# A change to a kernel

A Trainium2 kernel in Tile for eight cores. Each change is traced through the code before it is run; then its result is given, and at the end why.

## The inputs

From the reference program:

~~~python
kernel_name = 'mk_early_fusion_d1_tok_img1024_r4_c20d71'
~~~

The reference program's inputs, by name, type and shape, before any split over the cores:

~~~text
x: bfloat16 [64, 3, 112, 112]
txt: bfloat16 [64, 32, 256]
L0_tok_W1: bfloat16 [768, 256]
L0_tok_b1: bfloat16 [256]
L0_tok_W2: bfloat16 [256, 256]
L0_tok_b2: bfloat16 [256]
L0_attn_w_attn: bfloat16 [768, 256]
L0_attn_w_proj: bfloat16 [256, 256]
L0_ffn_ln1_w: bfloat16 [256]
L0_ffn_ln1_b: bfloat16 [256]
L0_ffn_ln2_w: bfloat16 [256]
L0_ffn_ln2_b: bfloat16 [256]
L0_ffn_attn_gate_w: bfloat16 [256, 8]
L0_ffn_q_w: bfloat16 [8, 256, 128]
L0_ffn_q_b: bfloat16 [8, 128]
L0_ffn_k_w: bfloat16 [256, 128]
L0_ffn_k_b: bfloat16 [128]
L0_ffn_v_w: bfloat16 [256, 128]
L0_ffn_v_b: bfloat16 [128]
L0_ffn_o_w: bfloat16 [8, 128, 256]
L0_ffn_o_b: bfloat16 [8, 256]
L0_ffn_rel_table: bfloat16 [129, 128]
L0_ffn_ff_gate_w: bfloat16 [256, 16]
L0_ffn_ff_w1: bfloat16 [16, 256, 128]
L0_ffn_ff_b1: bfloat16 [16, 128]
L0_ffn_ff_w2: bfloat16 [16, 128, 256]
L0_ffn_ff_b2: bfloat16 [16, 256]
~~~

## The kernel

This version passes the check below.

~~~python
from contextlib import nullcontext
import concourse.bass as bass
import concourse.tile as tile
from concourse import bass_isa, mybir
from concourse.masks import make_identity
BF = mybir.dt.bfloat16
F32 = mybir.dt.float32
AF = mybir.ActivationFunctionType
ALU = mybir.AluOpType
AX = mybir.AxisListType
NI = 8
T = 81
NT = NI * T
D = 256
P = 108
NTILE = NT // P
EPS = 1e-5
SHIFT = 56.0
RC_LO, RC_HI = 1e-36, 1e33
NPE = (5, 10)
ACT_E = (6, 8, 10, 12, 14)
EORD = tuple(range(16))
LAG = 2
PEG = (0, 1, 2, 3)
AHEAD = {("consts", 1): -200}
GRP = (((0, 3),), ((0, 2), (2, 1)))
def input_shard_spec():
    return {
        "x": (("core_a", "core_b", "hbm"), None, None, None),
        "txt": (("core_a", "core_b", "hbm"), None, None),
    }
def kernel(tc: tile.TileContext, ins: dict, outs: list) -> None:
    nc = tc.nc
    out = outs[0]
    W = {k: v for k, v in ins.items()}
    with (
        tc.tile_pool(name="const", bufs=1) as cp,
        tc.tile_pool(name="work", bufs=2) as wp,
        tc.tile_pool(name="psa", bufs=1, space=bass.MemoryType.PSUM) as ppa,
        tc.tile_pool(name="ps2", bufs=2, space=bass.MemoryType.PSUM) as pp2,
        tc.tile_pool(name="ps1", bufs=2, space=bass.MemoryType.PSUM) as pp1,
    ):
        ecm = tc.tile_pool(name="early", bufs=1)
        ep = ecm.__enter__()
        def ps_acc():
            return ppa.tile([128, 1024], F32, name="acc")
        def ps_up():
            return pp2.tile([128, 512], F32, name="up")
        half_now = [1]
        def ps_one(shape, dt=F32):
            return pp1.tile(shape, dt, name="one%d" % half_now[0])
        xs = ep.tile([112, 3, 8, 112], BF, name="xs")
        xap = ins["x"][:, :, :, :].rearrange("b c (gq py) w -> b gq c (py w)", py=8)
        for c in range(3):
            nc.sync.dma_start(out=xs[:, c].rearrange("p a w -> p (a w)"), in_=xap[:, :, c, :])
        nc.scalar.preload_act_table_set("natural_log_exp_and_others")
        w1 = ep.tile([128, 6, D], BF, name="w1")
        nc.sync.dma_start(out=w1[:], in_=W["L0_tok_W1"][:, :].rearrange("(kc p) d -> p kc d", p=128))
        warm = ep.tile([128, 512], BF, name="warm")
        nc.vector.memset(warm[:], 0.0)
        ident = cp.tile([128, 128], BF, name="ident")
        make_identity(nc, ident[:])
        wps = ps_one([128, 512])
        c01 = cp.tile([T, 4, T], BF, name="c01")
        nc.gpsimd.memset(c01[:], 1.0)
        nc.gpsimd.affine_select(out=c01[:], in_=c01[:], pattern=[[0, 4], [1, T]], compare_op=ALU.is_ge, fill=0.0, base=0, channel_multiplier=-1)
        mneg = cp.tile([128, 4, T], BF, name="mneg")
        nc.gpsimd.memset(mneg[:], 0.0)
        nc.gpsimd.affine_select(out=mneg[:T], in_=mneg[:T], pattern=[[0, 4], [1, T]], compare_op=ALU.is_ge, fill=-30000.0, base=0, channel_multiplier=-1)
        kk = ep.tile([T, 1], F32, name="kk")
        nc.gpsimd.iota(kk[:], pattern=[[0, 1]], base=1 - T, channel_multiplier=1, allow_small_or_imprecise_dtypes=True)
        wk = cp.tile([T, 16], F32, name="wk")
        for hd in range(16):
            nc.gpsimd.memset(wk[:, hd:hd + 1], 2.0 ** (-0.5 * (hd + 1)))
        nc.vector.tensor_scalar_mul(wk[:], wk[:], kk[:])
        for k in range(7):
            nc.tensor.matmul(wps[:], warm[:, 0:128], warm[:], start=True, stop=True)
        HORD = [8 * m + 2 * r + par for r in range(4) for m in range(2) for par in range(2)]
        last = nc.scalar.activation(wk[:], wk[:], AF.Exp)
        with tc.issue_after(last.ins):
            tsilu = nc.scalar.preload_act_table_set("silu_and_others")
        vrow = ep.tile([34, 128], BF, name="vrow")
        o = 0
        VOFF = {}
        for nm, n in (("L0_ffn_ln1_w", 2), ("L0_ffn_ln1_b", 2), ("L0_ffn_ln2_w", 2),
                      ("L0_ffn_ln2_b", 2), ("L0_ffn_q_b", 8), ("L0_ffn_k_b", 1), ("L0_ffn_v_b", 1), ("L0_ffn_ff_b1", 16)):
            VOFF[nm] = (o, n)
            o += n
        def load_vec(eng, nm):
            o, n = VOFF[nm]
            a = W[nm]
            eng.dma_start(out=vrow[o:o + n, :], in_=a[:, :] if len(a.shape) == 2 else a[:].rearrange("(n p) -> n p", p=128))
        b1row = ep.tile([2, 128], BF, name="b1row")
        nc.sync.dma_start(out=b1row[:], in_=W["L0_tok_b1"][:].rearrange("(n p) -> n p", p=128))
        w2 = ep.tile([128, 2, D], BF, name="w2")
        nc.sync.dma_start(out=w2[:], in_=W["L0_tok_W2"][:, :].rearrange("(kc p) d -> p kc d", p=128))
        txt = ep.tile([128, 2, D], BF, name="txt")
        nc.sync.dma_start(out=txt[:], in_=ins["txt"][:, :, :].rearrange("(a b) t d -> (b t) a d", a=2))
        b2 = ep.tile([128, D], BF, name="b2")
        nc.vector.memset(b2[:], 0.0)
        nc.sync.dma_start(out=b2[0:1, :], in_=W["L0_tok_b2"][:].rearrange("(o d) -> o d", o=1))
        wa = ep.tile([128, 6, D], BF, name="wa")
        nc.sync.dma_start(out=wa[:], in_=W["L0_attn_w_attn"][:, :].rearrange("(oc p) c -> p oc c", p=128))
        wpn = ep.tile([128, 2, D], BF, name="wpn")
        nc.sync.dma_start(out=wpn[:], in_=W["L0_attn_w_proj"][:, :].rearrange("(oc p) c -> p oc c", p=128))
        for nm in VOFF:
            load_vec(nc.gpsimd, nm)
        kw = cp.tile([128, 2, 128], BF, name="kw")
        nc.sync.dma_start(out=kw[:], in_=W["L0_ffn_k_w"][:, :].rearrange("(c p) h -> p c h", p=128))
        vw = cp.tile([128, 2, 128], BF, name="vw")
        nc.sync.dma_start(out=vw[:], in_=W["L0_ffn_v_w"][:, :].rearrange("(c p) h -> p c h", p=128))
        rt = ep.tile([128, 2, 128], BF, name="rt")
        nc.sync.dma_start(out=rt[:, 0, :], in_=W["L0_ffn_rel_table"][0:128, :])
        nc.sync.dma_start(out=rt[0:1, 1, :], in_=W["L0_ffn_rel_table"][128:129, :])
        agw = cp.tile([128, 2, 8], BF, name="agw")
        nc.sync.dma_start(out=agw[:], in_=W["L0_ffn_attn_gate_w"][:, :].rearrange("(c p) h -> p c h", p=128))
        qw = cp.tile([128, 8, 2, 128], BF, name="qw")
        nc.sync.dma_start(out=qw[:].rearrange("p e c h -> p (e c) h"), in_=W["L0_ffn_q_w"][:, :, :].rearrange("e (c p) h -> p (e c) h", p=128))
        ow = cp.tile([128, 8, D], BF, name="ow")
        nc.sync.dma_start(out=ow[:], in_=W["L0_ffn_o_w"][:, :, :].rearrange("e h d -> h e d"))
        ob = cp.tile([8, D], BF, name="ob")
        nc.sync.dma_start(out=ob[:], in_=W["L0_ffn_o_b"][:, :])
        fgw = cp.tile([128, 2, 16], BF, name="fgw")
        nc.sync.dma_start(out=fgw[:], in_=W["L0_ffn_ff_gate_w"][:, :].rearrange("(c p) h -> p c h", p=128))
        fb2 = cp.tile([16, D], BF, name="fb2")
        nc.sync.dma_start(out=fb2[:], in_=W["L0_ffn_ff_b2"][:, :])
        fw1 = cp.tile([128, 16, 2, 128], BF, name="fw1")
        nc.sync.dma_start(out=fw1[:].rearrange("p e c h -> p (e c) h"), in_=W["L0_ffn_ff_w1"][:, :, :].rearrange("e (c p) h -> p (e c) h", p=128))
        fw2 = cp.tile([128, 16, D], BF, name="fw2")
        nc.sync.dma_start(out=fw2[:], in_=W["L0_ffn_ff_w2"][:, :, :].rearrange("e h d -> h e d"))
        eps_t = cp.tile([128, 1], F32, name="eps_t")
        nc.vector.memset(eps_t[:], EPS)
        eps2_t = cp.tile([128, 1], F32, name="eps2_t")
        nc.vector.memset(eps2_t[:], EPS * EPS)
        shift_t = cp.tile([128, 1], F32, name="shift_t")
        nc.vector.memset(shift_t[:], -SHIFT)
        ones = cp.tile([128, 1], BF, name="ones")
        nc.vector.memset(ones[:], 1.0)
        pm = cp.tile([128, 2], F32, name="pm")
        nc.vector.reduce_sum(
            pm[:].rearrange("p (a o) -> p a o", o=1),
            ident[:].rearrange("p (b a r) -> p a b r", a=2, r=16), axis=AX.XY)
        Sel = ep.tile([128, 4 * T], BF, name="Sel")
        nc.vector.memset(Sel[:], 0.0)
        for i in range(4):
            nc.vector.tensor_copy(Sel[32 * i:32 * i + 32, i * T + 49:(i + 1) * T], ident[32 * i:32 * i + 32, 32 * i:32 * i + 32])
        imask = ep.tile([128, 4, T], BF, name="imask")
        nc.vector.memset(imask[:], 0.0)
        nc.vector.memset(imask[0:1, :, 0:49], 1.0)
        nc.vector.tensor_scalar_mul(pm[:], pm[:], 0.25)
        pT = ep.tile([128, 3, 784], BF, name="pT")
        xr = ep.tile([112, 3, 7, 8, 16], BF, name="xr")
        for c in range(3):
            nc.vector.tensor_copy(xr[:, c], xs[:, c].rearrange("p py (gw px) -> p gw py px", gw=7))
            tp = (ps_up() if c < 2 else ps_acc())[:].bitcast(BF)[:, 0:784].rearrange("p (gw q) -> p gw q", q=112)
            for gw in range(7):
                nc.tensor.transpose(tp[:, gw, :], xr[:, c, gw, :, :].rearrange("p a b -> p (a b)"), ident[:112, :112])
            nc.vector.tensor_copy(pT[:, c], tp.rearrange("p gw q -> p (gw q)"))
        b1T = ep.tile([128, 2], F32, name="b1T")
        tp = ps_one([128, 2], BF)
        nc.tensor.transpose(tp[:], b1row[:], ident[:2, :2])
        nc.vector.tensor_copy(b1T[:], tp[:])
        sT = ep.tile([128, 2, NI, T], BF, name="sT")
        nc.gpsimd.memset(sT[:, :, :, 49:], 0.0)
        half_now[0] = 0
        tps = [ps_one([128, 392]), ps_one([128, 392])]
        half_now[0] = 1
        for kc in range(6):
            for dh in range(2):
                nc.tensor.matmul(tps[dh][:], w1[:, kc, dh * 128:(dh + 1) * 128],
                                 pT[:, kc // 2].rearrange("p (n f) -> p f n", f=2)[:, kc % 2], start=(kc == 0), stop=(kc == 5))
        for b in range(0, NI, 4):
            for dh in range(2):
                with tc.issue_after(tsilu.ins):
                    last = nc.scalar.activation(
                        sT[:, dh, b:b + 4, 0:49].rearrange("p b (gh gw) -> p b gh gw", gw=7),
                        tps[dh][:].rearrange("p (gw b gh) -> p b gh gw", gw=7, b=8)[:, b:b + 4],
                        AF.Silu, bias=b1T[:, dh:dh + 1],
                    )
        with tc.issue_after(last.ins):
            tload = nc.scalar.preload_act_table_set("natural_log_exp_and_others")
        vT = cp.tile([128, 34], F32, name="vT")
        tp = ps_one([128, 34], BF)
        nc.tensor.transpose(tp[:], vrow[:], ident[:34, :34])
        nc.vector.tensor_copy(vT[:], tp[:])
        def vec(nm, i=0):
            return vT[:, VOFF[nm][0] + i:VOFF[nm][0] + i + 1]
        waT = cp.tile([128, 2, 768], BF, name="waT")
        wpT = cp.tile([128, 2, D], BF, name="wpT")
        def weights(_):
            for c in range(2):
                tp = ps_one([128, 768], BF)
                for oc in range(6):
                    nc.tensor.transpose(tp[:, oc * 128:(oc + 1) * 128], wa[:, oc, c * 128:(c + 1) * 128], ident[:])
                nc.scalar.copy(waT[:, c, :], tp[:])
            yield
        def weights2(_):
            tp = ps_one([128, 2, D], BF)
            for c in range(2):
                for oc in range(2):
                    nc.tensor.transpose(tp[:, c, oc * 128:(oc + 1) * 128], wpn[:, oc, c * 128:(c + 1) * 128], ident[:])
            nc.vector.tensor_copy(wpT[:], tp[:])
            yield
        SC = 128.0 ** -0.5
        R = cp.tile([128, 161 + 47], BF, name="R")
        rbe = cp.tile([128, 2], F32, name="rbe")
        vb16 = cp.tile([128, 17], BF, name="vb16")
        nb1 = cp.tile([128, 16], F32, name="nb1")
        def prep(_):
            tp = ps_one([128, 2, 128], BF)
            nc.tensor.transpose(tp[:, 0, :], rt[:, 0, :], ident[:])
            nc.tensor.transpose(tp[:, 1, 0:1], rt[0:1, 1, :], ident[0:1, 0:1])
            nc.vector.tensor_scalar_mul(rbe[:, 0:1], tp[:, 0, 0:1], SC)
            nc.vector.tensor_scalar_mul(rbe[:, 1:2], tp[:, 1, 0:1], SC)
            nc.vector.tensor_scalar_mul(R[:, 16:144], tp[:, 0, :], SC)
            nc.gpsimd.tensor_copy(R[:, 0:16], rbe[:, 0:1].to_broadcast([128, 16]))
            nc.gpsimd.tensor_copy(R[:, 144:208], rbe[:, 1:2].to_broadcast([128, 64]))
            o1 = VOFF["L0_ffn_ff_b1"][0]
            nc.gpsimd.tensor_copy(vb16[:, 0:16], vT[:, o1:o1 + 16])
            nc.gpsimd.tensor_copy(vb16[:, 16:17], vec("L0_ffn_v_b"))
            for e in ACT_E:
                nc.gpsimd.memset(vb16[:, e:e + 1], 0.0)
            nc.gpsimd.tensor_scalar_mul(nb1[:], vT[:, o1:o1 + 16], -1.0)
            yield
        Cm = cp.tile([8, D], BF, name="Cm")
        C2 = cp.tile([16, D], BF, name="C2")
        def consts(_):
            ps = ps_one([128, 2, 24])
            for dc in range(2):
                dsl = slice(dc * 128, (dc + 1) * 128)
                for e in range(8):
                    nc.tensor.matmul(ps[:, dc, e:e + 1], ow[:, e, dsl], vb16[:, 16:17], start=True, stop=True)
                for e in range(16):
                    nc.tensor.matmul(ps[:, dc, 8 + e:9 + e], fw2[:, e, dsl], vb16[:, e:e + 1], start=True, stop=True)
            cs = wp.tile([128, 2, 24], BF, name="cs", bufs=1)
            nc.vector.tensor_copy(cs[:], ps[:])
            yield
            for n, o, dst, add in ((8, 0, Cm, ob), (16, 8, C2, fb2)):
                tp = ps_one([n, 2, 128], BF)
                for dc in range(2):
                    nc.tensor.transpose(tp[:, dc, :], cs[:, dc, o:o + n], ident[:])
                nc.vector.tensor_tensor(dst[:], tp[:].rearrange("p a b -> p (a b)"), add[:], ALU.add)
            yield
        sTf = sT[:].rearrange("p c b t -> p c (b t)")
        h = cp.tile([P, NTILE, D], F32, name="h")
        h1 = cp.tile([P, NTILE, D], F32, name="h1")
        xT = cp.tile([128, 2, NT], BF, name="xT")
        Qm = cp.tile([128, 2, 2, NT], BF, name="Qm")
        kT = cp.tile([128, 2, NT], BF, name="kT")
        Vx = cp.tile([T, NI, 16, 17], BF, name="Vx")
        nc.gpsimd.tensor_copy(Vx[:, :, :, 16], wk[:].rearrange("p (o h) -> p o h", o=1).to_broadcast([T, NI, 16]))
        yT = cp.tile([128, 2, NT], BF, name="yT")
        x1T = cp.tile([128, 2, NT], BF, name="x1T")
        qT = cp.tile([128, 8, NT], BF, name="qT")
        k2T = cp.tile([128, 2, 372], BF, name="k2T")
        nc.gpsimd.memset(k2T[:, :, 324:], 0.0)
        V2 = cp.tile([128, NI, 128], BF, name="V2")
        PT2s = [cp.tile([128, 32 * T + 47], BF, name="PT2%d" % a) for a in range(2)]
        fbfs = [cp.tile([128, 32], BF, name="fbf%d" % a) for a in range(2)]
        G2s = [cp.tile([128, 3, 16], BF, name="G2%d" % a) for a in range(2)]
        for t in (V2, *PT2s, *fbfs, *G2s):
            nc.gpsimd.memset(t[64:128], 0.0)
        PTall = [[cp.tile([T, 16 * T + 47], BF, name="PT%d%d" % (a, k)) for k in range(3)] for a in range(2)]
        for t in PTall[0] + PTall[1]:
            nc.gpsimd.memset(t[:, 16 * T:], 0.0)
        for t in PT2s:
            nc.gpsimd.memset(t[0:64, 32 * T:], 0.0)
        ctT = cp.tile([128, 8, NT], BF, name="ctT")
        gT = cp.tile([8, NT], BF, name="gT")
        x2 = cp.tile([P, NTILE, D], F32, name="x2")
        hx = cp.tile([P, NTILE, D], F32, name="hx")
        x2T = cp.tile([128, 2, NT], BF, name="x2T")
        g2T = cp.tile([16, NT], BF, name="g2T")
        fins = {0: cp.tile([P, 3 * D], BF, name="fin0"), 3: cp.tile([P, 2 * D + 2], BF, name="fin3"), 5: cp.tile([P, D], BF, name="fin5")}
        nc.gpsimd.memset(fins[3][:, 2 * D:], 0.0)
        def bcast(dst, row):
            nc.sync.dma_start(out=dst, in_=row.to_broadcast([128, row.shape[1]]))
        class Norm:
            def __init__(self, ha, nm, sc=1.0, bias=None):
                self.nm, self.sc, self.bias = nm, sc, bias or eps_t
                self.mv = wp.tile([P, 3, 2], F32, name="mv" + nm)
                self.rs = wp.tile([P, 3], F32, name="rs" + nm)
            def tile(self, jj, src):
                st = wp.tile([P, 6], F32, name="st" + self.nm)
                nc.vector.bn_stats(st[:], src)
                nc.vector.bn_aggr(self.mv[:, jj, :], st[:])
                rsqrt(self.rs[:, jj:jj + 1], self.mv[:, jj, 1:2], self.nm, self.sc, self.bias)
        def rsqrt(dst, var, nm, sc=1.0, bias=None):
            ln = wp.tile([P, dst.shape[1]], F32, name="ln" + nm)
            nc.scalar.activation(ln[:], var, AF.Ln, bias=(bias or eps_t)[:P, :], scale=sc)
            nc.scalar.activation(dst, ln[:], AF.Exp, scale=-0.5)
        def to_T(srct, ha, norm, dstT, w=None, b=None, nm=""):
            tp = ps_one([128, 2, 324], BF)
            for jj in range(3):
                xb = wp.tile([P, D], BF, name="xb")
                nc.vector.tensor_scalar(xb[:], srct[:, ha * 3 + jj, :], norm.mv[:, jj, 0:1], norm.rs[:, jj:jj + 1], ALU.subtract, ALU.mult)
                for c in range(2):
                    nc.tensor.transpose(tp[:, c, jj * P:(jj + 1) * P], xb[:, c * 128:(c + 1) * 128], ident[:P, :P])
            sl = slice(ha * 324, (ha + 1) * 324)
            if w is None:
                nc.vector.tensor_copy(dstT[:, :, sl], tp[:])
            else:
                nc.vector.tensor_scalar(dstT[:, 0, sl], tp[:, 0, :], vec(w, 0), vec(b, 0), ALU.mult, ALU.add)
                nc.scalar.activation(dstT[:, 1, sl], tp[:, 1, :], AF.Identity, bias=vec(b, 1), scale=vec(w, 1))
        norms = {}
        def tok_out(ha):
            norms[ha] = Norm(ha, "a")
            for jj in range(3):
                j = ha * 3 + jj
                ps = ps_one([P, D])
                tl = slice(jj * P, (jj + 1) * P)
                nc.tensor.matmul(ps[:], Sel[:, tl], txt[:, ha, :], start=True, stop=False)
                nc.tensor.matmul(ps[:], imask[:].rearrange("o i t -> o (i t)")[:, tl], b2[:], start=False, stop=False)
                for c in range(2):
                    nc.tensor.matmul(ps[:], sTf[:, c, j * P:(j + 1) * P], w2[:, c, :], start=False, stop=(c == 1))
                nc.scalar.copy(h[:, j, :], ps[:])
                norms[ha].tile(jj, ps[:])
                yield
        def attn_qkv(ha):
            to_T(h, ha, norms[ha], xT)
            yield
            sl = slice(ha * 324, (ha + 1) * 324)
            for m in range(2):
                ps = ps_one([128, 324])
                for c in range(2):
                    nc.tensor.matmul(ps[:], waT[:, c, m * 128:(m + 1) * 128], xT[:, c, sl], start=(c == 0), stop=(c == 1))
                nc.scalar.activation(Qm[:, m, 0, sl], ps[:], AF.Copy, scale=pm[:, 0:1])
                nc.vector.tensor_scalar_mul(Qm[:, m, 1, sl], ps[:], pm[:, 1:2])
                ps = ps_up()[:, 0:324] if ha == 0 else ps_one([128, 324])[:]
                for c in range(2):
                    nc.tensor.matmul(ps, waT[:, c, 256 + m * 128:256 + (m + 1) * 128], xT[:, c, sl], start=(c == 0), stop=(c == 1))
                nc.vector.tensor_copy(kT[:, m, sl], ps)
                yield
        def attn_core(ha, safe=False):
            PTs = {}
            def mask_s(S, r):
                if r in PEG:
                    nc.tensor.matmul(S, ident[:], mneg[:].rearrange("p a q -> p (a q)"), start=True, stop=False, skip_group_check=True)
            def mask(PT, r):
                if r in PEG:
                    return
                P4 = PT[:, r * 324:(r + 1) * 324]
                if r == 0:
                    nc.vector.tensor_tensor(P4, P4, c01[:].rearrange("p a q -> p (a q)"), ALU.mult)
                else:
                    P4 = P4.rearrange("p (a q) -> p a q", a=4)
                    nc.gpsimd.affine_select(out=P4, in_=P4, pattern=[[0, 4], [1, T]], compare_op=ALU.is_ge, fill=0.0, base=0, channel_multiplier=-1)
            def exp_bias(r, S, PT):
                for b in range(4):
                    hd = HORD[r * 4 + b]
                    nc.vector.scalar_tensor_tensor(Sf[:, b * T:(b + 1) * T], distm[:], 2.0 ** (-0.5 * (hd + 1)), S[:, b * T:(b + 1) * T],
                                                   ALU.mult, ALU.add)
                exp_safe(PT[:, r * 324:(r + 1) * 324], 324)
            def scores(ii):
                s0 = (ha * 4 + ii) * T
                PT = PTs[ii] = PTall[ha][ii % 3]
                Ss = {2: ps_up(), 3: ps_up()}
                for r in (2, 3):
                    mask_s(Ss[r][:, 0:324], r)
                for m in range(2):
                    for r in (2, 3):
                        nc.tensor.matmul(Ss[r][:T, m * 162:(m + 1) * 162], kT[32 * r:32 * r + 32, m, s0:s0 + T],
                                         Qm[32 * r:32 * r + 32, m, :, s0:s0 + T], start=r not in PEG, stop=r not in PEG or m == 1,
                                         skip_group_check=True)
                for r in (2, 3):
                    if safe:
                        exp_bias(r, Ss[r][:T, 0:324], PT)
                        continue
                    nc.scalar.activation(PT[:, r * 324:(r + 1) * 324], Ss[r][:T, 0:324], AF.Exp)
                    mask(PT, r)
                S2 = ps_acc()
                for r in range(2):
                    mask_s(S2[:, 512 * r:512 * r + 324], r)
                for m in range(2):
                    for r in range(2):
                        o = 512 * r + 162 * m
                        nc.tensor.matmul(S2[:T, o:o + 162], kT[32 * r:32 * r + 32, m, s0:s0 + T],
                                         Qm[32 * r:32 * r + 32, m, :, s0:s0 + T], start=r not in PEG, stop=r not in PEG or m == 1,
                                         skip_group_check=True)
                if safe:
                    for r in range(2):
                        exp_bias(r, S2[:T, 512 * r:512 * r + 324], PT)
                else:
                    nc.scalar.activation(PT[:, 0:648].rearrange("p (a b) -> p a b", a=2),
                                         S2[:T, :].rearrange("p (a b) -> p a b", a=2)[:, :, 0:324], AF.Exp)
                    for r in range(2):
                        mask(PT, r)
            yb = wp.tile([T, 4, 16, 16], BF, name="yb")
            def values(ii):
                i = ha * 4 + ii
                PT = PTs[ii]
                yps = ps_one([128, 16, 17])
                for idx, hd in enumerate(HORD):
                    nc.tensor.matmul(yps[:, hd, :], PT[:, idx * T:idx * T + 128], Vx[:, i, hd, :], start=True, stop=True)
                rc = rcA[:, i, :]
                nc.vector.reciprocal(rc, yps[:T, :, 16])
                nc.vector.tensor_tensor(yb[:, ii], yps[:T, :, 0:16], rc.rearrange("p (a o) -> p a o", o=1).to_broadcast([T, 16, 16]), ALU.mult)
            def vproj(i2):
                ps = ps_one([128, 2, D])
                i0 = ha * 4 + i2 * 2
                for ii in range(2):
                    for c in range(2):
                        nc.tensor.matmul(ps[:T, ii, :], xT[:, c, (i0 + ii) * T:(i0 + ii + 1) * T], waT[:, c, 512:768], start=(c == 0), stop=(c == 1))
                pv = ps[:T].rearrange("p i (hh d) -> p i hh d", d=16)
                if safe:
                    nc.scalar.copy(Vx[:, i0:i0 + 2, :, 0:16], pv)
                    nc.vector.memset(Vx[:, i0:i0 + 2, :, 16:17], 1.0)
                else:
                    nc.vector.tensor_tensor(Vx[:, i0:i0 + 2, :, 0:16], pv,
                                            wk[:].rearrange("p (o h e) -> p o h e", o=1, e=1).to_broadcast([T, 2, 16, 16]), ALU.mult)
            scores(0)
            yield
            for ii in range(4):
                if ii < 3:
                    scores(ii + 1)
                    yield
                if ii < 2:
                    vproj(ii)
                    yield
                values(ii)
                yield
            tp = ps_one([128, 2, 4, 82], BF)
            for ii in range(4):
                for c in range(2):
                    nc.tensor.transpose(tp[:, c, ii, 0:T], yb[:, ii].rearrange("p a b -> p (a b)")[:, c * 128:(c + 1) * 128], ident[:T, :T])
            sl = slice(ha * 324, (ha + 1) * 324)
            nc.scalar.copy(yT[:, :, sl].rearrange("p c (i t) -> p c i t", t=T), tp[:, :, :, 0:T])
            norms[ha] = Norm(ha, "b", 1.0 + EPS, eps2_t)
            for jj in range(3):
                j = ha * 3 + jj
                ps = ps_one([P, D])
                for c in range(2):
                    nc.tensor.matmul(ps[:], yT[:, c, j * P:(j + 1) * P], wpT[:, c, :], start=(c == 0), stop=(c == 1))
                nc.vector.tensor_tensor(h1[:, j, :], ps[:], h[:, j, :], ALU.add)
                norms[ha].tile(jj, h1[:, j, :])
            yield
        def topk_gates(lg, n, a, E_, G, nm):
            m8 = wp.tile([n, a, 8], F32, name="m8" + nm)
            for k in range(a):
                nc.vector.max(out=m8[:, k, :], in_=lg[:, k, :])
            d = wp.tile([n, a, E_], F32, name="d" + nm)
            nc.vector.tensor_tensor(d[:], lg, m8[:, :, 0:1].to_broadcast([n, a, E_]), ALU.subtract)
            nc.scalar.activation(d[:], d[:], AF.Exp)
            mk = wp.tile([n, a, E_], F32, name="mk" + nm)
            nc.vector.tensor_tensor(mk[:], lg, m8[:, :, 1:2].to_broadcast([n, a, E_]), ALU.is_ge)
            nc.vector.tensor_tensor(mk[:], mk[:], d[:], ALU.mult)
            s = wp.tile([n, a], F32, name="s" + nm)
            nc.vector.reduce_sum(s[:], mk[:], axis=AX.X)
            nc.vector.reciprocal(s[:], s[:])
            nc.vector.tensor_tensor(G, mk[:], s[:].rearrange("p (a o) -> p a o", o=1).to_broadcast([n, a, E_]), ALU.mult)
        Gs = {}
        def moa_qkv(ha):
            mv = norms[ha].mv
            to_T(h1, ha, norms[ha], x1T, "L0_ffn_ln1_w", "L0_ffn_ln1_b")
            r1 = wp.tile([P, 3], F32, name="r1")
            rsqrt(r1[:], mv[:, :, 1], "b1")
            for jj in range(3):
                j = ha * 3 + jj
                nc.gpsimd.tensor_scalar(x2[:, j, :], h1[:, j, :], mv[:, jj, 0:1], r1[:, jj:jj + 1], ALU.subtract, ALU.mult)
            yield
            sl = slice(ha * 324, (ha + 1) * 324)
            ps = ps_one([128, 324])
            for c in range(2):
                nc.tensor.matmul(ps[:], kw[:, c, :], x1T[:, c, sl], start=(c == 0), stop=(c == 1))
            km = wp.tile([128, 4], F32, name="km")
            nc.vector.reduce_sum(km[:], ps[:].rearrange("p (i t) -> p i t", t=T), axis=AX.X)
            nc.vector.tensor_scalar_mul(km[:], km[:], -SC / T)
            nc.vector.scalar_tensor_tensor(k2T[:, ha, 0:324].rearrange("p (i t) -> p i t", t=T), ps[:].rearrange("p (i t) -> p i t", t=T), SC,
                                           km[:].rearrange("p (i o) -> p i o", o=1).to_broadcast([128, 4, T]), ALU.mult, ALU.add)
            yield
            for e in range(8):
                ps = ps_one([128, 324])
                for c in range(2):
                    nc.tensor.matmul(ps[:], qw[:, e, c, :], x1T[:, c, sl], start=(c == 0), stop=(c == 1))
                if e % 4 != 1:
                    nc.scalar.activation(qT[:, e, sl], ps[:], AF.Identity, bias=vec("L0_ffn_q_b", e))
                else:
                    nc.vector.tensor_scalar_add(qT[:, e, sl], ps[:], vec("L0_ffn_q_b", e))
                if e % 2:
                    yield
            lg = ps_one([128, 4, 8])
            for ii in range(4):
                i = ha * 4 + ii
                for c in range(2):
                    nc.tensor.matmul(lg[:T, ii, :], x1T[:, c, i * T:(i + 1) * T], agw[:, c, :], start=(c == 0), stop=(c == 1))
            G = Gs[ha] = wp.tile([T, 4, 8], F32, name="G")
            topk_gates(lg[:T], T, 4, 8, G[:], "g1")
            ps = ps_one([128, 4, 128])
            for ii in range(4):
                i = ha * 4 + ii
                for c in range(2):
                    nc.tensor.matmul(ps[:T, ii, :], x1T[:, c, i * T:(i + 1) * T], vw[:, c, :], start=(c == 0), stop=(c == 1))
            nc.scalar.copy(V2[:T, ha * 4:ha * 4 + 4, :], ps[:T])
            yield
        QB = [(0, 14), (14, 14), (28, 14), (42, 13), (55, 13), (68, 13)]
        def moa_core(ha, safe=False):
            G = Gs[ha]
            PT2 = PT2s[ha]
            qv = qT[:].rearrange("p e (i t) -> p e i t", t=T)
            sl = slice(ha * 324, (ha + 1) * 324)
            for q0, nb in QB:
                S = ps_one([128, 512])
                Sv = S[:, 0:32 * nb].rearrange("p (i e q) -> p i e q", i=4, e=8)
                for ii in range(4):
                    i = ha * 4 + ii
                    nc.tensor.matmul(Sv[:, ii], k2T[:, ha, ii * T:ii * T + 128], qv[:, :, i, q0:q0 + nb],
                                     start=(ii == 0), stop=False, skip_group_check=True)
                for q in range(nb):
                    st = 80 - (q0 + q)
                    nc.tensor.matmul(Sv[:, :, :, q], R[:, st:st + 128],
                                     qv[:, :, ha * 4:ha * 4 + 4, q0 + q].rearrange("p e i -> p i e"),
                                     start=False, stop=(q == nb - 1), skip_group_check=True)
                PTv = PT2[:T, 0:32 * T].rearrange("p (g q) -> p g q", q=T)[:, :, q0:q0 + nb]
                if safe:
                    nc.vector.tensor_copy(Sf[:, 0:32 * nb], S[:T, 0:32 * nb])
                    exp_safe(PTv, 32 * nb, lambda a: a.rearrange("p (g q) -> p g q", q=nb))
                else:
                    nc.scalar.activation(PTv, S[:T, 0:32 * nb].rearrange("p (g q) -> p g q", q=nb), AF.Exp, bias=shift_t[:T, :])
                yield
            sm = ps_one([128, 32])
            for j in range(32):
                nc.tensor.matmul(sm[:, j:j + 1], PT2[:, j * T:j * T + 128], ones[:], start=True, stop=True)
            nc.vector.reciprocal(rcB[:, ha, :], sm[:T, :])
            fbf = fbfs[ha]
            nc.vector.tensor_tensor(fbf[:T], rcB[:, ha, :], G[:].rearrange("p a e -> p (a e)"), ALU.mult)
            Gb = wp.tile([T, 4, 8], BF, name="Gb")
            nc.vector.tensor_copy(Gb[:], G[:])
            gtp = ps_one([8, 4, 82], BF)
            for ii in range(4):
                nc.tensor.transpose(gtp[:, ii, 0:T], Gb[:, ii, :], ident[:T, :T])
            nc.vector.tensor_copy(gT[:, sl].rearrange("p (i t) -> p i t", t=T), gtp[:, :, 0:T])
            yield
            for ii in range(4):
                i = ha * 4 + ii
                for g in range(2):
                    cx = ps_one([128, 324])
                    nc.tensor.matmul(cx[:], V2[:, i, :], PT2[:, (ii * 8 + g * 4) * T:(ii * 8 + g * 4 + 4) * T], start=True, stop=True)
                    fb = ps_up()
                    for b in range(4):
                        nc.tensor.matmul(fb[:, b * T:(b + 1) * T], fbf[:, ii * 8 + g * 4 + b:ii * 8 + g * 4 + b + 1].to_broadcast([128, 128]),
                                         ident[:, :T], start=True, stop=True)
                    fs = wp.tile([128, 324], BF, name="fs")
                    nc.scalar.copy(fs[:], fb[:, 0:324])
                    nc.vector.tensor_tensor(
                        ctT[:, g * 4:g * 4 + 4, i * T:(i + 1) * T],
                        cx[:].rearrange("p (e q) -> p e q", e=4),
                        fs[:].rearrange("p (e q) -> p e q", e=4), ALU.mult)
                yield
            norms[ha] = Norm(ha, "c")
            for jj in range(3):
                j = ha * 3 + jj
                ps = ps_one([P, D])
                tsl = slice(j * P, (j + 1) * P)
                nc.tensor.matmul(ps[:], gT[:, tsl], Cm[:], start=True, stop=False)
                for e in range(8):
                    nc.tensor.matmul(ps[:], ctT[:, e, tsl], ow[:, e, :], start=False, stop=(e == 7))
                nc.vector.tensor_tensor(x2[:, j, :], ps[:], x2[:, j, :], ALU.add)
                norms[ha].tile(jj, x2[:, j, :])
                nc.gpsimd.tensor_tensor(hx[:, j, :], x2[:, j, :], h1[:, j, :], ALU.add)
                yield
        def exp_safe(dst, n, view=lambda a: a):
            nc.gpsimd.partition_all_reduce(Mx[:, 0:n], Sf[:, 0:n], T, bass_isa.ReduceOp.max)
            nc.vector.tensor_tensor(Sf[:, 0:n], Sf[:, 0:n], Mx[:, 0:n], ALU.subtract)
            nc.vector.tensor_scalar_max(Sf[:, 0:n], Sf[:, 0:n], -150.0)
            nc.scalar.activation(dst, view(Sf[:, 0:n]), AF.Exp)
        gbcs = {}
        gbps = {}
        rows = [nc.dram_tensor("row%d" % a, [1, 16 * 324], BF)[:, :] for a in range(2)]
        def moe_gate(ha):
            to_T(x2, ha, norms[ha], x2T, "L0_ffn_ln2_w", "L0_ffn_ln2_b")
            sl = slice(ha * 324, (ha + 1) * 324)
            lg = ps_one([P, 3, 16])
            for jj in range(3):
                j = ha * 3 + jj
                for c in range(2):
                    nc.tensor.matmul(lg[:, jj, :], x2T[:, c, j * P:(j + 1) * P], fgw[:, c, :], start=(c == 0), stop=(c == 1))
            G2 = G2s[ha]
            topk_gates(lg[:], P, 3, 16, G2[:P], "g2")
            gtp = ps_one([16, 324], BF)
            for jj in range(3):
                nc.tensor.transpose(gtp[:, jj * P:(jj + 1) * P], G2[:P, jj, :], ident[:P, :P])
            nc.vector.tensor_copy(g2T[:, sl], gtp[:])
            grow = rows[ha]
            nc.sync.dma_start(out=grow, in_=g2T[:, sl])
            gbc = gbcs[ha] = wp.tile([128, 11, 324], BF, name="gbc")
            for e0, e1 in ((5, 8), (8, 12), (12, 16)) if ha == 0 else ((10, 16),):
                bcast(gbc[:, e0 - NPE[ha]:e1 - NPE[ha], :].rearrange("p e t -> p (e t)"), grow[:, e0 * 324:e1 * 324])
            for e in range(NPE[ha]):
                gb = ps_one([128, 324])
                for jj in range(3):
                    nc.tensor.matmul(gb[:, jj * P:(jj + 1) * P], G2[:, jj, e:e + 1].to_broadcast([128, 128]), ident[:, :P],
                                     start=True, stop=True)
                gp = gbps[ha, e] = wp.tile([128, 324], BF, name="gbp%d" % e, bufs=2 if e < 5 else 1)
                nc.scalar.copy(gp[:], gb[:])
            yield
        def moe(ha):
            gbc = gbcs[ha]
            banks = (0, -1)
            for t0, nt in GRP[ha]:
                acc = ps_acc() if ha == 0 else pp1.tile([128, 512], F32, name="one1")
                def av(jj):
                    return acc[:P, jj * D:(jj + 1) * D]
                h0, s0 = t0 * P, ha * 324 + t0 * P
                n = nt * P
                hTs = {}
                def up(e):
                    k = e % len(banks)
                    ps = (ps_up() if banks[k] < 0 else pp1.tile([128, 512], F32, name="one%d" % banks[k]))[:, 0:n]
                    for c in range(2):
                        nc.tensor.matmul(ps, fw1[:, e, c, :], x2T[:, c, s0:s0 + n], start=(c == 0), stop=(c == 1))
                    gate = gbps[ha, e][:, h0:h0 + n] if e < NPE[ha] else gbc[:, e - NPE[ha], h0:h0 + n]
                    hT = hTs[e] = wp.tile([128, 324], BF, name="hT", bufs=4)
                    if e in ACT_E:
                        hr = wp.tile([128, 324], BF, name="hr", bufs=4)
                        nc.scalar.activation(hr[:, 0:n], ps, AF.Relu, bias=vec("L0_ffn_ff_b1", e))
                        (nc.gpsimd if nt > 1 else nc.vector).tensor_tensor(hT[:, 0:n], hr[:, 0:n], gate, ALU.mult)
                    else:
                        nc.vector.scalar_tensor_tensor(hT[:, 0:n], ps, nb1[:, e:e + 1], gate, ALU.max, ALU.mult)
                def down(e):
                    for jj in range(nt):
                        nc.tensor.matmul(av(jj), hTs[e][:, jj * P:(jj + 1) * P], fw2[:, e, :], start=False, stop=(e == 15),
                                         skip_group_check=True)
                for jj in range(nt):
                    nc.tensor.matmul(av(jj), g2T[:, s0 + jj * P:s0 + (jj + 1) * P], C2[:], start=(jj % 2 == 0), stop=False,
                                     skip_group_check=True)
                for k in range(16 + LAG):
                    if k < 16:
                        up(EORD[k])
                    if k >= LAG:
                        down(EORD[k - LAG])
                    yield
                for jj in range(nt):
                    j = ha * 3 + t0 + jj
                    nc.vector.tensor_tensor(fins[ha * 3 + t0][:, jj * D:(jj + 1) * D], av(jj), hx[:, j, :], ALU.add)
                send((ha * 3 + t0, nt))
                yield
        flags = []
        ets = {}
        def check_sums():
            ok = wp.tile([T, 192], F32, name="ok")
            nc.vector.tensor_scalar(ok[:], rcs[:], RC_LO, None, ALU.is_gt)
            nc.vector.scalar_tensor_tensor(ok[:], rcs[:], RC_HI, ok[:], ALU.is_lt, ALU.mult)
            mn = wp.tile([T, 1], F32, name="mn")
            nc.vector.tensor_reduce(mn[:], ok[:], axis=AX.X, op=ALU.min)
            fl = fins[3][:, 2 * D:2 * D + 1]
            nc.vector.tensor_scalar(fl[:T], mn[:], -1.0, 1.0, ALU.mult, ALU.add)
        def global_flag():
            et = ets[3]
            sm = cp.tile([P, 1], F32, name="fsm")
            nc.vector.tensor_reduce(sm[:], et[:, :, 2 * D], axis=AX.X, op=ALU.add)
            smb = cp.tile([P, 1], BF, name="fsmb")
            nc.vector.tensor_copy(smb[:], sm[:])
            ps = ps_up()
            nc.tensor.matmul(ps[0:1, 0:1], smb[:], ones[:P, :], start=True, stop=True)
            fi = cp.tile([1, 1], mybir.dt.int32, name="fi")
            nc.vector.tensor_copy(fi[:], ps[0:1, 0:1])
            return nc.values_load(fi[:], min_val=0, max_val=8 * P)
        def send(*pieces):
            for j0, nj in pieces:
                if j0 not in ets:
                    ets[j0] = lp.tile([P, 8, fins[j0].shape[1]], BF, name="every%d" % j0)
            with tc.collective(replica_groups=[list(range(8))], shared_outs=[ets[j0][:] for j0, _ in pieces], sems=len(pieces)) as cc:
                for (j0, _), recv in zip(pieces, cc.sems):
                    cc.remote_dma_broadcast_einops(ets[j0][:], fins[j0][:], remote_sem=recv, repeat="R p f -> S p R f")
                for (j0, _), recv in zip(pieces, cc.sems):
                    cc.wait_inc(recv, 16, acquire=[ets[j0][:]])
            ov = out[:, :, :].rearrange("b t d -> (b t) d").rearrange("(r j p) d -> p r j d", r=8, p=P)
            for j0, nj in pieces:
                for jj in range(nj):
                    nc.sync.dma_start(out=ov[:, :, j0 + jj, :], in_=ets[j0][:, :, jj * D:(jj + 1) * D])
        def steps(fn, ha, **kw):
            g = fn(ha, **kw)
            done = False
            while not done:
                ahead = AHEAD.get((fn.__name__, ha), 0)
                with nc.named_scope("%s%d" % (fn.__name__, ha)), tc.high_priority(ahead) if ahead else nullcontext():
                    half_now[0] = ha
                    try:
                        next(g)
                    except StopIteration:
                        done = True
                if not done:
                    yield
        def run(*gens):
            gens = list(gens)
            while gens:
                for g in list(gens):
                    try:
                        next(g)
                    except StopIteration:
                        gens.remove(g)
        def seq(*pairs):
            for fn, ha in pairs:
                yield from steps(fn, ha)
        def later(n, g):
            for _ in range(n):
                yield
            yield from g
        rcs = cp.tile([T, 192], F32, name="rcs")
        rcA = rcs[:, 0:128].rearrange("p (i h) -> p i h", h=16)
        rcB = rcs[:, 128:192].rearrange("p (a h) -> p a h", h=32)
        run(seq((tok_out, 0), (weights, 1), (tok_out, 1), (weights2, 1)))
        half = (attn_core, moa_qkv, moa_core, moe_gate)
        run(seq(*[(f, 0) for f in (attn_qkv,) + half]), later(3, seq(*[(f, 1) for f in (attn_qkv, prep, consts) + half])))
        ecm.__exit__(None, None, None)
        lcm = tc.tile_pool(name="late", bufs=1, reuse_waits="tile")
        lp = lcm.__enter__()
        check_sums()
        run(steps(moe, 0), later(15, steps(moe, 1)))
        bad = global_flag()
        with tc.If(bad > 0):
            scr = wp.tile([128, 11, 324], BF, name="gbc")[:].rearrange("p e t -> p (e t)").bitcast(F32)[:T]
            Sf, Mx = scr[:, 0:512], scr[:, 512:1024]
            distm = cp.tile([T, T], F32, name="distm")
            nc.gpsimd.iota(distm[:], pattern=[[-1, T]], base=0, channel_multiplier=1, allow_small_or_imprecise_dtypes=True)
            nc.gpsimd.affine_select(out=distm[:], in_=distm[:], pattern=[[1, T]], compare_op=ALU.is_ge, fill=-1e30, base=0, channel_multiplier=-1)
            for ha in range(2):
                run(steps(attn_core, ha, safe=True))
                run(steps(moa_qkv, ha))
                run(steps(moa_core, ha, safe=True))
                run(steps(moe_gate, ha))
                run(steps(moe, ha))
        lcm.__exit__(None, None, None)
~~~

## The check

Each version is built for the chip and then run in the instruction-level simulator with its race detector on. The run must end, and the outputs must be finite and agree with the reference within bounds. A version can fail by a data race, a semaphore race, a deadlock, NaN or inf, wrong values, a read of memory that it has not written, or a refusal by the build. The simulator fills memory that was never written with NaN and refuses most reads of bytes that still belong to an earlier tile. Tile gives a tile its slot at its first write; tiles of one tag take their slots in the order in which the code first writes them, while other ready work may be reordered; a deadlock over slots is found when the kernel is built. The race detector takes semaphore waits and drains, with what follows from them, as order. Queue order serves between TensorE's matmuls and transposes, except in the row-tile case below; on another engine it does not order a compute instruction's write after an earlier compute instruction's read, whatever the distance. It also counts as data races, when nothing orders them, two engines on one PSUM bank and 32-partition quadrant, reads included; two matmuls from different row tiles of one tiling mode into one bank and quadrant; and two Pool instructions in which different Q7 cores both read or both write the same 16 partitions, the cores being counted from each operand's start partition. A wait on an engine's compute instruction covers its earlier compute instructions. Most reads of SBUF or PSUM bytes last written under another tensor's name are refused, padding included.

## Change 1, to the kernel above

~~~diff
--- before.py
+++ after.py
@@ -390,6 +390,8 @@
                 i = ha * 4 + ii
                 PT = PTs[ii]
                 yps = ps_one([128, 16, 17])
+                for _ in range(2):
+                    nc.tensor.matmul(yps[:].rearrange("p a b -> p (a b)"), ident[:], warm[:, 0:272], start=True, stop=True)
                 for idx, hd in enumerate(HORD):
                     nc.tensor.matmul(yps[:, hd, :], PT[:, idx * T:idx * T + 128], Vx[:, i, hd, :], start=True, stop=True)
                 rc = rcA[:, i, :]
~~~

### Trace

1. The diff has one hunk, in `values(ii)` of `attn_core`. Two TensorE matmuls go before the sixteen value matmuls. They write `yps` (tag `one0`/`one1`, pool `ps1`), flattened to [128, 272] fp32, with stationary `ident[:]` (pool `const`) and moving `warm[:, 0:272]` (pool `early`). No semaphore is written by hand and no tag is new.

2. Are the operands legal? `ident` is [128,128] bf16 and `warm` is [128,512] bf16, so K=128, M=128, N=272. The output is 272·4 = 1088 bytes, inside one 2 KiB bank and below 512 columns. The flattening merges 16·17 contiguous elements. Both inputs are in SBUF, the output in PSUM: legal.

3. Do the added results leak into the value sums? Each added matmul has `start=True`, and so does each `nc.tensor.matmul(yps[:, hd, :], ..., start=True, stop=True)`. The Trainium skill's PSUM page says a first_mm matmul clears the bank's bits and overwrites its own output. The sixteen heads at 17 columns cover all 272 columns on 128 partitions, so every added element is replaced. The added values are ident.T @ 0 = 0 anyway.

4. Can the new writes race in PSUM? The value matmuls have K=81, too tall for a 32- or 64-row tile, so they and the K=128 matmuls use the full rows. They follow on the same queue, where matmuls complete in program order. The K=32 score matmuls write `up` and `acc`, which are other banks. The earlier holder of the `one` slot is waited for at the new tile's first write, now the first added matmul. The reciprocal on VectorE still comes after the last head. No conflict arises here.

5. Who writes `warm` before the read? `nc.vector.memset(warm[:], 0.0)` fills all 512 columns at the start; `ident` is filled by `make_identity`. In the ordinary pass, `run(seq(*[(f, 0) ...` calls `attn_core` for ha=0 and 1, four `values` each: 16 added matmuls, all traced while `early` is open. These reads are sound.

6. Is `attn_core` traced anywhere else? Yes: under `with tc.If(bad > 0):` stands `run(steps(attn_core, ha, safe=True))`, for ha=0 and 1. `values` does not test `safe`, so 16 more matmuls read `warm` there. That code comes after `ecm.__exit__(None, None, None)` and after `lp` opens on the freed space with `reuse_waits="tile"`.

7. Did the safe path read `early` tiles before? `attn_core` used `ident`, `mneg`, `kT`, `Qm`, `PTall`, `xT`, `waT`, `wk`, `Vx`, `h`, `wpT` and others, all in `cp`, plus `yb` and others in `wp`. The early-only tiles `wa`, `wpn`, `rt`, `Sel`, `txt`, `w2` serve functions not called in the If. The `warm` read is therefore the first use past the pool's end.

8. Does a late tile fall on `warm`? In `early`, by declaration order, `xs` takes 3·8·112·2 = 5376 bytes, `w1` 3072, so `warm` lies near 8448–9472. In `late`, `every0` takes 8·768·2 = 12288 bytes, `every3` 8·514·2 = 8224 and `every5` 4096: 24608 bytes against about 31 KB in `early`. Exact placement is not printed, but when `late` begins at the same base its first 12288-byte tile covers `warm`; together the three reach well past it.

9. What order results? A tile's release depends on all its accessors, now including the matmuls in the If. The late tile over `warm` gets its slot at its first write, in `send`, and must wait for that release. The If is scheduled as one unit, and it needs `bad`, loaded from `ets[3]`; its own `moe` also calls `send` again on the same `ets[0]`, `ets[3]` and `ets[5]`. So the If follows the first sends, while a first send waits for `warm`, whose last reader is in the If. That is a cycle.

10. Does an untaken If escape it? The block is traced and scheduled whatever `bad` is at run time, so the slot cycle stands at build. If release were instead fixed at the pool's exit, the late read would be a use of a released tile, and an untaken branch might never show it at run time.

11. The ordinary-path matmuls are clean; the fault is the `warm` read in the safe path after `early` closes. The forecast is a slot deadlock found when the kernel is built, with an outright refusal of the stale tile second.

Verdict before the run: it deadlocks (chance of passing: 12 in 100).

### Result

The version deadlocked.

~~~text
concourse.bass_interp.DeadlockException: Deadlock detected!
Core 0, ins I-2071, BassTilePoolBoundary (release boundary of pool early) from kernel.py::707 deadlocked waiting for instruction I-3880, InstMatmult from kernel.py::394 to complete in instruction I-2071
Core 0, ins I-2071, BassTilePoolBoundary (release boundary of pool early) from kernel.py::707 deadlocked waiting for instruction I-2849, InstMatmult from kernel.py::394 to complete in instruction I-2071
Core 0, ins I-2071, BassTilePoolBoundary (release boundary of pool early) fr
~~~

## Trying a fix

Step 9 found this cycle; the message places its wait at I-2071, the release boundary of `early`, for line 394's I-3880 and I-2849, likely the If's `warm` reads (the third line is cut). The repair needs an initialised operand that outlives `early`: `mneg`, in `const`, costs no space.

~~~diff
--- before.py
+++ after.py
@@ -392,5 +392,5 @@
                 yps = ps_one([128, 16, 17])
                 for _ in range(2):
-                    nc.tensor.matmul(yps[:].rearrange("p a b -> p (a b)"), ident[:], warm[:, 0:272], start=True, stop=True)
+                    nc.tensor.matmul(yps[:].rearrange("p a b -> p (a b)"), ident[:], mneg[:].rearrange("p a q -> p (a q)")[:, 0:272], start=True, stop=True)
                 for idx, hd in enumerate(HORD):
                     nc.tensor.matmul(yps[:, hd, :], PT[:, idx * T:idx * T + 128], Vx[:, i, hd, :], start=True, stop=True)
~~~

Both added matmuls then read only `const` tiles, so no reader of `early` remains in the If. `mneg` has 324 columns, is filled on all 128 partitions and already serves as moving operand with `ident` in `mask_s`. Its 0 and -30000 entries are finite, and the sixteen `start=True` value matmuls overwrite all 272 columns. The remaining risk is a changed schedule that exposes another wait; it is small. Chance of passing: 93 in 100.

The patched version passed the check.

The pass confirms that the added matmuls can stay on both paths once their operand outlives `early`. The patch cures the fault: no instruction in the If reads `early` any more. Nothing of the change's count or shape is lost; only the operand differs, since `mneg` holds large negative entries beside its zeros where `warm` held zeros alone. The patched version was not run on a chip.

## Why change 1 failed

The rule that decides the case is that a closed pool's release waits for every reader of its tiles, wherever the reader is traced; the message shows this for pool `early`. The rest of the cycle is read from the code: `bad` comes from `ets[3]`, allocated from `lp`. Before the change, every tile that the safe call of `attn_core` read lay in `const`, `work` or a PSUM pool, all open over the If.

On a chip. The build stops while the instructions are being ordered, so no program exists and nothing reaches a chip.

The trace in hindsight. The forecast was right. Step 6 decided it, by finding `attn_core` traced again after the pool's exit; step 9 joined that to `ets[3]` and `bad`.

Step 7 is false in one item: for the safe path it lists `wk`, but with `safe` true `vproj` takes `nc.scalar.copy` and a memset, and `wk` stands only in the `else`. Its conclusion about `early` holds.

Step 8 adds up correctly, and its placement was a guess, as it said. The message does not test it: it names the boundary of the whole pool, where step 9 had a first send that "waits for `warm`", and the printed part does not say what waits behind that boundary.

The result settles step 10's doubt: the late read held the boundary when the kernel was built, before any branch could be taken or left untaken.

To carry over. When an edit makes a helper read one more tile, find every place that traces the helper, including a fallback under an If, and check that the tile's pool is still open at each, above all where a later pool's data decides the If.
